# LayerNorm, dynamic time-warping alignment to context, and a quantized feed-forward block

A Trainium2 kernel in raw Bass, and a series of changes to it. Each change is traced through the code, then its result is given.

The kernel normalizes each of eight token batches and forms distances to 77 context rows with tensor-engine matmuls, then sends the costs through DRAM into a skewed layout on 128 partitions. The vector engine runs the time-warping recurrence as one scan per diagonal step, and the vector and tensor engines walk the path back through `walked` and `bank[6]`. The path selects context rows that are added to `X`, and a second normalization feeds two matmul layers whose operands are rounded to integer grids and held in bf16. Large SBUF buffers are reused through views: `wqb`, for example, is `ybuf` seen as bf16. Each engine has its own program, and named semaphores with explicit counts order every exchange between engines and with the DMAs issued by the sync and scalar engines.

## The inputs

The reference program's inputs, by name, type and shape:

~~~text
x: float32 [8, 512, 512]
ctx_1024: float32 [8, 77, 512]
L0_ffn_w1: float32 [2048, 512]
L0_ffn_b1: float32 [2048]
L0_ffn_w2: float32 [512, 2048]
L0_ffn_b2: float32 [512]
~~~

## The kernel

This version passes the check below.

~~~python
import concourse.bass as bass
from concourse import mybir
from concourse.alu_op_type import AluOpType as ALU
from contextlib import ExitStack
ACT = mybir.ActivationFunctionType
AX = mybir.AxisListType.X
F32 = mybir.dt.float32
BF16 = mybir.dt.bfloat16
P = 128
B, S, D = 8, 512, 512
T = 77
FF = 2048
Q = S // P
K = D // P
NF = FF // P
NT = B * Q
BIG = 1.0e30
EPS_LN = 1.0e-5
EPS_Q = 1.0e-8
MAGIC = 12582912.0
TWO23 = 8388608.0
C = P // B
CW = S // C + 1
SK = T + C - 1
RW = CW + 1
LAST = S - 1 - (C - 1) * CW
PAD = C * CW
DIAG = 40.0
OUT = 128.0
def constants(np):
    import ml_dtypes
    p = np.arange(P)
    c = RW - np.arange(RW, dtype=np.float32)
    step = np.eye(P) + np.where((p[:, None] // C == p[None, :] // C) & (p[:, None] == p[None, :] + 1), 1 / OUT, 0)
    first = np.where(p % C == 0, 0, BIG)
    begin = np.where(p % C == C - 1, RW - 1 - LAST, 0)
    return {
        "identity": np.eye(P, dtype=np.float32),
        "identity_bf": np.eye(P).astype(ml_dtypes.bfloat16),
        "walk_step": step.astype(ml_dtypes.bfloat16),
        "codes": np.broadcast_to(np.concatenate([c, c + DIAG]), (P, 2 * RW)).astype(np.float32).copy(),
        "ends": np.stack([first, begin], 1).astype(np.float32),
    }
def build(nc, x, ctx_in, w1, b1, w2, b2, identity, identity_bf, walk_step, codes_in, ends_in, out):
    with ExitStack() as stack:
        def sb(name, shape, dt=F32):
            return stack.enter_context(nc.sbuf_tensor(name, shape, dt))
        def sem(name):
            return stack.enter_context(nc.semaphore(name))
        big = sb("big", [P, 4 * NF * S])
        xq_store = sb("xq_store", [P, NF * S])
        w1q_store = sb("w1q_store", [P, 2 * Q * S])
        w2q_store = sb("w2q_store", [P, 2 * Q * S])
        ctx_rows = sb("ctx_rows", [P, B, D])
        ybuf = sb("ybuf", [P, 4, 512])
        ident = sb("ident", [P, P])
        identb = sb("identb", [P, P], BF16)
        walk = sb("walk", [P, P], BF16)
        codes = sb("codes", [P, 2 * RW])
        ends = sb("ends", [P, 2])
        stats = sb("stats", [P, Q, 6])
        mv = sb("mv", [P, Q, 2])
        small = sb("small", [P, 8, Q])
        aa = sb("aa", [P, B])
        tiny = sb("tiny", [P, 1])
        magic = sb("magic", [P, 1])
        walked = sb("walked", [P, SK], BF16)
        wcodes = sb("wcodes", [P, 4, SK], BF16)
        span = sb("span", [P, 2, P])
        rmax = sb("rmax", [P, Q])
        ymax = sb("ymax", [P, NT + 4])
        wsc = sb("wsc", [P, 3, 20])
        bcol = sb("bcol", [P, NF])
        aff = sb("aff", [P, 6, NF])
        qrow = sb("qrow", [1, 8])
        qsc = sb("qsc", [P, 2, 2])
        onesr = sb("onesr", [1, P])
        hmax = sb("hmax", [P, B * 4])
        x2_dram = nc.dram_tensor("x2_dram", (B, P, Q, D), F32, kind="Internal").ap()
        h_dram = nc.dram_tensor("h_dram", (4, P, NF * S), F32, kind="Internal").ap()
        cost_dram = nc.dram_tensor("cost_dram", (B, C * (SK + 1) * CW), F32, kind="Internal").ap()
        s2_dram = nc.dram_tensor("s2_dram", (K, P), F32, kind="Internal").ap()
        half = 2 * NF * S
        X = big[:, 0:half].rearrange("p (b q d) -> p b q d", b=B, q=Q)
        Y2T = big[:, half:2 * half].rearrange("p (b k s) -> p b k s", b=B, k=K)
        H = big[:, :].rearrange("p (n f s) -> p n f s", n=4, f=NF)
        o = half
        R = big[:, o:o + (SK + 2) * RW]
        o += (SK + 2) * RW
        M = big[:, o:o + SK * RW]
        o += SK * RW
        COST = big[:, o:o + SK * CW]
        o += SK * CW
        L = big[:, o:o + SK * RW]
        o += SK * RW
        F = big[:, o:o + SK * RW]
        o += SK * RW
        assert o <= 2 * half
        ctxT = F[:, 0:K * B * T].rearrange("p (k n) -> p k n", k=K)
        dist = [z[:, 0:4 * PAD].rearrange("p (n s) -> p n s", n=4) for z in (R, M)]
        bbw = R[:, 4 * PAD:4 * PAD + 2 * Q * T].rearrange("p (n q i) -> p n q i", n=2, q=Q)
        tail = big[:, 2 * half - 2048:2 * half]
        spans = [tail[0:T, 264 * n:264 * n + 264].bitcast(BF16) for n in range(2)]
        path = [tail[0:T, 528 + 528 * n:528 + 528 * n + PAD] for n in range(2)]
        RAW = xq_store[:, :].rearrange("p (n s) -> p n s", n=NF)
        XQ = xq_store[:, :].bitcast(BF16).rearrange("p (b k s) -> p b k s", b=B, k=K)
        HQ = xq_store[:, :].bitcast(BF16).rearrange("p (n f s) -> p n f s", n=2, f=NF)
        Y = w1q_store[:, :].rearrange("p (n q d) -> p n q d", n=2, q=Q)
        YT = w2q_store[:, :].rearrange("p (n k s) -> p n k s", n=2, k=K)
        W1 = w1q_store[:, :].bitcast(BF16).rearrange("p (k f) -> p k f", k=K)
        W2 = w2q_store[:, :].bitcast(BF16).rearrange("p (f d) -> p f d", f=NF)
        XB = w1q_store[:, :].rearrange("p (n q d) -> p n q d", n=2, q=Q)
        s2row = ctx_rows[:, 0, :]
        b2row = ctx_rows[:, 1, :]
        brow = [ctx_rows[:, 2 + n, :] for n in range(6)]
        wqb = ybuf[:, :, :].rearrange("p n s -> p (n s)").bitcast(BF16).rearrange("p (n s) -> p n s", n=8)
        bank = [stack.enter_context(nc.psum_tensor(f"bank{n}", [P, 512], F32)) for n in range(8)]
        s_dve = sem("s_dve")
        s_const = sem("s_const")
        s_ctx = sem("s_ctx")
        s_x = [sem(f"s_xin{b}") for b in range(B)]
        s_raw = [sem(f"s_raw{n}") for n in range(3)]
        s_zero = sem("s_zero")
        s_gz = sem("s_gz")
        s_gw = [sem(f"s_gw{n}") for n in range(2)]
        s_cost = sem("s_cost")
        s_tiny = sem("s_tiny")
        s_wmax = sem("s_wmax")
        s_ctp = sem("s_ctp")
        s_ctc = sem("s_ctc")
        s_var = sem("s_var")
        s_sd = sem("s_sd")
        s_y = sem("s_y")
        s_ytp = sem("s_ytp")
        s_ytc = sem("s_ytc")
        s_bb = sem("s_bb")
        s_d = sem("s_d")
        s_d2 = sem("s_d2")
        s_s0 = sem("s_s0")
        s_rc = sem("s_rc")
        s_c = sem("s_c")
        s_v = sem("s_v")
        s_wt = sem("s_wt")
        s_wq = sem("s_wq")
        s_wtp = sem("s_wtp")
        s_wtc = sem("s_wtc")
        s_dp = sem("s_dp")
        s_look = sem("s_look")
        s_step = sem("s_step")
        s_dsk = sem("s_dsk")
        s_dskp = sem("s_dskp")
        s_ab = sem("s_ab")
        s_path = sem("s_path")
        s_ex = sem("s_ex")
        s_x2 = sem("s_x2")
        s_nb = sem("s_nb")
        s_y2 = sem("s_y2")
        s_y2p = sem("s_y2p")
        s_y2c = sem("s_y2c")
        s_spill = sem("s_spill")
        s_mx = sem("s_mx")
        s_mxp = sem("s_mxp")
        s_qr = sem("s_qr")
        s_qb = sem("s_qb")
        s_qs = sem("s_qs")
        s_xt = sem("s_xt")
        s_xq = sem("s_xq")
        s_aff = sem("s_aff")
        s_l1 = sem("s_l1")
        s_h = sem("s_h")
        s_hm = sem("s_hm")
        s_hsp = [sem(f"s_hsp{n}") for n in range(4)]
        s_hre = [sem(f"s_hre{n}") for n in range(4)]
        s_ht = sem("s_ht")
        s_hq = sem("s_hq")
        s_xb = [sem(f"s_xb{n}") for n in range(2)]
        s_xbb = sem("s_xbb")
        s_l2 = sem("s_l2")
        s_o = sem("s_o")
        s_sum = sem("s_sum")
        s_out = [sem(f"s_out{n}") for n in range(2)]
        s_s2w = sem("s_s2w")
        s_s2r = sem("s_s2r")
        s_b1 = sem("s_b1")
        s_rows = sem("s_rows")
        block = stack.enter_context(nc.Block())
        x_v = x.rearrange("b (q p) d -> b p q d", p=P)
        out_v = out.rearrange("b (q p) d -> b p q d", p=P)
        w1_v = w1.rearrange("(n p) d -> p n d", p=P)
        w2_v = w2.rearrange("(n p) (h f) -> p n h f", p=P, h=4)
        order = [4, 5, 6, 7, 0, 1, 2, 3]
        @block.sync
        def _(sp):
            sp.dma_start(ctx_rows[0:T, :, :], ctx_in.rearrange("b i d -> i b d")).then_inc(s_ctx, 16)
            for dst, src in ((ident, identity), (identb, identity_bf), (walk, walk_step), (codes, codes_in),
                             (ends, ends_in)):
                sp.dma_start(dst[:, :], src).then_inc(s_const, 16)
            sp.dma_start(X[:, 0, :, :], x_v[0]).then_inc(s_x[0], 16)
            sp.dma_start(RAW.rearrange("p (n h) s -> p n h s", n=4), w2_v).then_inc(s_raw[0], 16)
            for b in range(1, 4):
                sp.dma_start(X[:, b, :, :], x_v[b]).then_inc(s_x[b], 16)
            sp.wait_ge(s_wmax, 1)
            sp.dma_start(RAW, w1_v).then_inc(s_raw[1], 16)
            for b in range(4, B):
                sp.dma_start(X[:, b, :, :], x_v[b]).then_inc(s_x[b], 16)
            with nc.allow_non_contiguous_dma(reason="2048 words, off the critical path"):
                sp.dma_start(bcol[:, :], b1.rearrange("(n p) -> p n", p=P)).then_inc(s_b1, 16)
            sp.wait_ge(s_zero, 1)
            for b in range(B):
                sp.dma_start(cost_dram[b, 0:C * SK * CW].rearrange("(c t) -> c t", c=C),
                             COST[C * b:C * b + C, :]).then_inc(s_gz, 16)
            sp.dma_start(cost_dram[:, C * SK * CW:].rearrange("b (o n) -> (b o) n", o=1),
                         COST[0:B, 0:C * CW]).then_inc(s_gz, 16)
            sp.wait_ge(s_gz, 16 * (B + 1))
            for b in range(B):
                sp.wait_ge(s_c, b + 1)
                skewed = cost_dram[b].rearrange("(c z) -> c z", c=C)[:, 0:T * CW]
                sp.dma_start(skewed.rearrange("c (i j) -> i c j", j=CW),
                             dist[b % 2][0:T, 3, :].rearrange("i (c j) -> i c j", j=CW)).then_inc(s_gw[b % 2], 16)
            for n in range(2):
                sp.wait_ge(s_gw[n], 16 * B // 2)
            for b in range(B):
                sp.dma_start(COST[C * b:C * b + C, :],
                             cost_dram[b, 0:C * SK * CW].rearrange("(c t) -> c t", c=C)).then_inc(s_cost, 16)
            sp.wait_ge(s_wq, NF)
            sp.dma_start(RAW.rearrange("p (n h) s -> p n h s", n=4), w2_v).then_inc(s_raw[2], 16)
            for b in range(B):
                sp.wait_ge(s_x2, (b + 1) * Q)
                sp.dma_start(x2_dram[b], X[:, b, :, :]).then_inc(s_spill, 16)
            sp.wait_ge(s_s2w, 16)
            sp.wait_ge(s_ex, B * Q)
            sp.dma_start(s2row, s2_dram.rearrange("n (o p) -> o (n p)", o=1).broadcast_to([P, D])).then_inc(s_s2r, 16)
            sp.dma_start(brow[0], b2.rearrange("(o n) -> o n", o=1).broadcast_to([P, D])).then_inc(s_s2r, 16)
            for n in range(4):
                for g in range(4):
                    sp.wait_ge(s_h, n * NF + 4 * g + 4)
                    sp.dma_start(h_dram[n, :, g * 2048:g * 2048 + 2048],
                                 H[:, n, 4 * g:4 * g + 4, :]).then_inc(s_hsp[n], 16)
            for i in range(B):
                if i == 0:
                    sp.wait_ge(s_spill, 16 * B)
                    sp.wait_ge(s_l1, B * NF)
                if i >= 2:
                    sp.wait_ge(s_out[i % 2], 16 * (i // 2))
                sp.dma_start(XB[:, i % 2, :, :], x2_dram[order[i]]).then_inc(s_xb[i % 2], 16)
                if i < 4:
                    for g in range(4):
                        sp.wait_ge(s_hq, 4 * i + g + 1)
                        if g == 0:
                            sp.wait_ge(s_hsp[i], 64)
                        sp.dma_start(H[:, i, 4 * g:4 * g + 4, :],
                                     h_dram[i, :, g * 2048:g * 2048 + 2048]).then_inc(s_hre[i], 16)
                if i >= 1:
                    sp.wait_ge(s_sum, Q * i)
                    sp.dma_start(out_v[order[i - 1]], XB[:, (i - 1) % 2, :, :]).then_inc(s_out[(i - 1) % 2], 16)
            sp.wait_ge(s_sum, Q * B)
            sp.dma_start(out_v[order[B - 1]], XB[:, (B - 1) % 2, :, :]).then_inc(s_out[(B - 1) % 2], 16)
            sp.wait_ge(s_out[0], 16 * B // 2)
            sp.wait_ge(s_out[1], 16 * B // 2)
        @block.gpsimd
        def _(pool):
            g = nc.gpsimd
            g.memset(COST, 0.0).then_inc(s_zero, 1)
            g.memset(tiny[:, :], 1e-30).then_inc(s_tiny, 1)
            g.memset(onesr[:, :], 1.0).then_inc(s_tiny, 1)
            g.memset(magic[:, :], MAGIC).then_inc(s_tiny, 1)
            for n in range(2):
                g.memset(dist[n][0:T, 3, S:PAD], BIG).then_inc(s_tiny, 1)
            pool.wait_ge(s_tiny, 5)
            for b in range(B):
                t = dist[b % 2][0:T]
                pool.wait_ge(s_rc, b + 1)
                g.tensor_tensor(t[:, 2, 0:S], t[:, 0, 0:S], t[:, 2, 0:S], ALU.mult).then_inc(s_v, 1)
                pool.wait_ge(s_v, b + 1)
                if b >= 2:
                    pool.wait_ge(s_gw[b % 2], 16 * (b // 2))
                g.tensor_tensor(t[:, 3, 0:S], t[:, 1, 0:S], t[:, 2, 0:S], ALU.add).then_inc(s_c, 1)
            for n in range(2 * NF):
                pool.wait_ge(s_wt, n + 1)
                if n >= 8:
                    pool.wait_ge(s_wtp, n - 7)
                g.tensor_scalar(wqb[:, n % 8, :], RAW[:, n % NF, :], MAGIC, 127.0, ALU.subtract,
                                ALU.min).then_inc(s_wq, 1)
            for b in range(B):
                pool.wait_ge(s_ab, b + 1)
                if b >= 2:
                    pool.wait_ge(s_ex, Q * (b - 1))
                g.tensor_tensor(path[b % 2], spans[0], spans[1], ALU.mult).then_inc(s_path, 1)
            pool.wait_ge(s_rows, 1)
            for i in range(B):
                pool.wait_ge(s_xb[i % 2], 16 * (i // 2 + 1))
                for q in range(Q):
                    g.tensor_tensor(XB[:, i % 2, q, :], XB[:, i % 2, q, :], b2row, ALU.add).then_inc(s_xbb, 1)
                for q in range(Q):
                    n = i * Q + q
                    pool.wait_ge(s_xbb, n + 1)
                    pool.wait_ge(s_o, n + 1)
                    g.tensor_tensor(XB[:, i % 2, q, :], XB[:, i % 2, q, :], ybuf[:, q, :], ALU.add).then_inc(s_sum, 1)
        @block.scalar
        def _(act):
            a = nc.scalar
            ID = ACT.Identity
            for n in range(2 * K):
                act.wait_ge(s_ctp, n + 1)
                k, h = n // 2, n % 2
                a.activation(ctxT[:, k, 4 * T * h:4 * T * h + 4 * T], bank[n % 4][:, 0:4 * T], ID).then_inc(s_ctc, 1)
            def roots(b):
                act.wait_ge(s_var, b + 1)
                a.activation(small[:, 1, :], small[:, 0, :], ACT.Sqrt).then_inc(s_sd, 1)
            def costs(b):
                t = dist[b % 2][0:T]
                act.wait_ge(s_d, b + 1)
                if b >= 2:
                    act.wait_ge(s_c, b - 1)
                a.activation(t[:, 0, 0:S], bank[4 + b % 2][0:T, :], ACT.Relu, bias=aa[0:T, b:b + 1],
                             scale=-2.0).then_inc(s_d2, 1)
                act.wait_ge(s_d2, b + 1)
                a.activation(t[:, 1, 0:S], t[:, 0, 0:S], ACT.Sqrt, bias=tiny[0:T, :]).then_inc(s_s0, 1)
            act.wait_ge(s_tiny, 5)
            act.wait_ge(s_bb, B)
            roots(0)
            for b in range(B):
                if b >= 2:
                    act.wait_ge(s_d, b - 1)
                for k in range(K):
                    act.wait_ge(s_ytp, b * K + k + 1)
                    a.activation(YT[:, b % 2, k, :], bank[k][:, :], ID).then_inc(s_ytc, 1)
                if b + 1 < B:
                    roots(b + 1)
                if b >= 1:
                    costs(b - 1)
            costs(B - 1)
            for n in range(2 * NF + 2):
                if n < 2 * NF:
                    if n == 0:
                        act.wait_ge(s_wmax, 3)
                    if n == NF:
                        act.wait_ge(s_raw[2], 16)
                    col = n if n < NF else NF + (n - NF) // 4
                    a.activation(RAW[:, n % NF, :], RAW[:, n % NF, :], ID, bias=magic[:, :],
                                 scale=wsc[:, 2, col:col + 1]).then_inc(s_wt, 1)
                m = n - 2
                if m >= 0:
                    act.wait_ge(s_wtp, m + 1)
                    src = bank[m % 2][:, 0:256].bitcast(BF16).rearrange("p (k f) -> p k f", k=4)
                    if m < NF:
                        dst = W1[:, :, m * P:m * P + P]
                    else:
                        dt_, h = (m - NF) // 4, (m - NF) % 4
                        dst = W2[:, 4 * h:4 * h + 4, dt_ * P:dt_ * P + P]
                    a.activation(dst, src, ID).then_inc(s_wtc, 1)
            with nc.allow_non_contiguous_dma(reason="512 words, off the critical path"):
                act.dma_start(s2_dram.rearrange("n p -> p n"), wsc[:, 1, NF:NF + 4]).then_inc(s_s2w, 16)
            for b in range(B):
                act.wait_ge(s_var, B + b + 1)
                a.activation(small[:, 1, :], small[:, 0, :], ACT.Sqrt).then_inc(s_sd, 1)
                act.wait_ge(s_nb, b + 1)
                if b >= 1:
                    act.wait_ge(s_y2p, K * b)
                for q in range(Q):
                    a.activation(ybuf[:, q, :], X[:, b, q, :], ID, bias=small[:, 6, q:q + 1],
                                 scale=small[:, 5, q:q + 1]).then_inc(s_y2, 1)
                for k in range(K):
                    act.wait_ge(s_y2p, b * K + k + 1)
                    a.activation(Y2T[:, b, k, :], bank[k][:, :], ID).then_inc(s_y2c, 1)
            def tokens_up(b):
                a.activation(Y2T[:, b, :, :], Y2T[:, b, :, :], ID, bias=magic[:, :],
                             scale=qsc[:, 0, 1:2]).then_inc(s_xt, 1)
            act.wait_ge(s_qs, 1)
            act.wait_ge(s_y2c, B * K)
            for b in range(B):
                tokens_up(b)
            act.wait_ge(s_aff, 1)
            act.wait_ge(s_spill, 16 * B)
            for n in range(B):
                if n == 2:
                    act.wait_ge(s_xq, B)
                for f in range(NF):
                    if n >= 4 and f == 0:
                        act.wait_ge(s_hsp[n - 4], 64)
                    act.wait_ge(s_l1, n * NF + f + 1)
                    if n >= 4 and f % 4 == 0:
                        act.wait_ge(s_hm, (n - 4) * 4 + f // 4 + 1)
                    a.activation(H[:, n % 4, f, :], bank[f % 8][:, :], ACT.Relu, bias=aff[:, 1, f:f + 1],
                                 scale=aff[:, 0, f:f + 1]).then_inc(s_h, 1)
            act.wait_ge(s_qs, 2)
            for i in range(B):
                for g in range(4):
                    if i >= 4:
                        act.wait_ge(s_hre[i - 4], 64)
                    a.activation(H[:, i % 4, 4 * g:4 * g + 4, :], H[:, i % 4, 4 * g:4 * g + 4, :], ID,
                                 bias=magic[:, :], scale=qsc[:, 1, 1:2]).then_inc(s_ht, 1)
        @block.vector
        def _(dve):
            v = nc.vector
            chain = [0]
            def link(ins):
                chain[0] += 1
                ins.then_inc(s_dve, 1)
                dve.wait_ge(s_dve, chain[0])
            def scales(at, n):
                link(v.tensor_scalar(wsc[:, 1, at:at + n], wsc[:, 0, at:at + n], EPS_Q, 1.0 / 127.0, ALU.max, ALU.mult))
                v.reciprocal(wsc[:, 2, at:at + n], wsc[:, 1, at:at + n]).then_inc(s_wmax, 1)
            def moments(b, src, last):
                for q in range(Q):
                    v.bn_stats(stats[:, q, :], src[:, q, :]).then_inc(s_dve, 1)
                chain[0] += Q
                dve.wait_ge(s_dve, chain[0])
                for q in range(Q):
                    v.bn_aggr(mv[:, q, :], stats[:, q, :]).then_inc(s_dve, 1)
                chain[0] += Q
                dve.wait_ge(s_dve, chain[0])
                v.tensor_scalar(small[:, 0, :], mv[:, :, 1], EPS_LN, None, ALU.add).then_inc(s_var, 1)
                dve.wait_ge(s_sd, last)
                link(v.reciprocal(small[:, 2, :], small[:, 1, :]))
                link(v.tensor_tensor(small[:, 3, :], small[:, 2, :], small[:, 2, :], ALU.mult))
                link(v.tensor_tensor(small[:, 3, :], small[:, 3, :], small[:, 0, :], ALU.mult))
                link(v.tensor_scalar(small[:, 3, :], small[:, 3, :], -0.5, 1.5, ALU.mult, ALU.add))
            dve.wait_ge(s_ctx, 16)
            for b in range(B):
                if b >= 2:
                    dve.wait_ge(s_bb, b - 1)
                v.tensor_tensor_reduce(dist[0][0:T, b % 2, 0:S], ctx_rows[0:T, b, :], ctx_rows[0:T, b, :], 1.0, 0.0,
                                       ALU.mult, ALU.add, aa[0:T, b:b + 1]).then_inc(s_bb, 1)
            def weights_max(n):
                dve.wait_ge(s_raw[n], 16)
                if n == 0:
                    link(v.tensor_reduce(wsc[:, 0, NF:NF + 4], RAW.rearrange("p (n h) s -> p n (h s)", n=4), AX,
                                         ALU.max, apply_absolute_value=True))
                    scales(NF, 4)
                else:
                    link(v.tensor_reduce(wsc[:, 0, 0:NF], RAW, AX, ALU.max, apply_absolute_value=True))
                    scales(0, NF)
            def after_costs(b):
                t = dist[b % 2][0:T]
                dve.wait_ge(s_s0, b + 1)
                v.reciprocal(t[:, 2, 0:S], t[:, 1, 0:S]).then_inc(s_rc, 1)
            for b in range(B):
                dve.wait_ge(s_x[b], 16)
                moments(b, X[:, b, :, :], b + 1)
                link(v.tensor_tensor(small[:, 5, :], small[:, 2, :], small[:, 3, :], ALU.mult))
                link(v.tensor_tensor(small[:, 4, :], small[:, 5, :], small[:, 5, :], ALU.mult))
                link(v.tensor_tensor(small[:, 4, :], small[:, 4, :], mv[:, :, 1], ALU.mult))
                if b >= 2:
                    dve.wait_ge(s_d, b - 1)
                v.tensor_scalar(bbw[:, b % 2, :, :], small[:, 4, :].unsqueeze(2).broadcast_to([P, Q, T]), -0.5 * D,
                                None, ALU.mult).then_inc(s_bb, 1)
                if b >= 2:
                    dve.wait_ge(s_ytp, K * (b - 1))
                for q in range(Q):
                    v.tensor_scalar(Y[:, b % 2, q, :], X[:, b, q, :], mv[:, q, 0:1], small[:, 5, q:q + 1],
                                    ALU.subtract, ALU.mult).then_inc(s_y, 1)
                dve.wait_ge(s_y, Q * (b + 1))
                if b == 1:
                    weights_max(0)
                if b == 5:
                    weights_max(1)
                if b >= 2:
                    after_costs(b - 2)
            after_costs(B - 2)
            after_costs(B - 1)
            v.memset(wsc[:, 0, 0:1], 0.0).then_inc(s_wmax, 1)
            def row(t, a, n):
                return R[:, t * RW + a:t * RW + a + n]
            left = [C * (i // C) + (i % C - 1) % C for i in range(32)]
            for n in range(2):
                dve.wait_ge(s_gw[n], 16 * B // 2)
            link(v.memset(R[:, 0:2 * RW], BIG))
            link(v.tensor_copy(R[:, 0:1], ends[:, 0:1]))
            v.memset(L, 0.0).then_inc(s_dve, 1)
            v.memset(F, OUT).then_inc(s_dve, 1)
            chain[0] += 2
            v.tensor_tensor(M[:, 0:CW], row(0, 1, CW), row(0, 0, CW), ALU.min).then_inc(s_dp, 1)
            dve.wait_ge(s_cost, 16 * B)
            for t in range(SK):
                dve.wait_ge(s_dp, 1 + 3 * t)
                v.tensor_tensor_scan(row(t + 1, 1, CW), M[:, t * CW:t * CW + CW], COST[:, t * CW:t * CW + CW],
                                     row(t + 1, 0, 1), ALU.min, ALU.add).then_inc(s_dp, 1)
                dve.wait_ge(s_dp, 2 + 3 * t)
                if t + 1 < SK:
                    v.tensor_tensor(M[:, (t + 1) * CW:(t + 2) * CW], row(t + 1, 1, CW), row(t + 1, 0, CW),
                                    ALU.min).then_inc(s_dp, 1)
                    v.stream_shuffle(row(t + 2, 0, 1), row(t + 1, CW, 1), left).then_inc(s_dp, 1)
            dve.wait_ge(s_dp, 2 + 3 * (SK - 1))
            dve.wait_ge(s_dve, chain[0])
            R3 = R.rearrange("p (t j) -> p t j", j=RW)
            M3 = M[:, 0:SK * CW].rearrange("p (t j) -> p t j", j=CW)
            L3 = L.rearrange("p (t j) -> p t j", j=RW)
            F3 = F.rearrange("p (t j) -> p t j", j=RW)
            v.tensor_tensor(L3[:, :, 1:RW], R3[:, 1:SK + 1, 0:CW], M3, ALU.is_lt).then_inc(s_dve, 1)
            v.tensor_tensor(F3[:, :, 1:RW], R3[:, 0:SK, 0:CW], R3[:, 0:SK, 1:RW], ALU.is_le).then_inc(s_dve, 1)
            chain[0] += 2
            dve.wait_ge(s_dve, chain[0])
            link(v.scalar_tensor_tensor(out=F3[:, :, 1:RW], in0=F3[:, :, 1:RW], scalar=DIAG + 1,
                                        in1=codes[:, 1:RW].unsqueeze(1).broadcast_to([P, SK, CW]),
                                        op0=ALU.mult, op1=ALU.add))
            link(v.scalar_tensor_tensor(out=F3[:, :, 1:RW], in0=L3[:, :, 1:RW], scalar=0.0, in1=F3[:, :, 1:RW],
                                        op0=ALU.is_equal, op1=ALU.mult))
            link(v.tensor_tensor_scan(M, L, F, OUT, ALU.mult, ALU.add))
            N3 = M.rearrange("p (t j) -> p t j", j=RW)
            both = codes[:, :].rearrange("p (n j) -> p n j", n=2)
            junk = F[:, 0:2 * RW].rearrange("p (n j) -> p n j", n=2)
            for n in range(SK):
                t = SK - 1 - n
                if n:
                    dve.wait_ge(s_step, n)
                at = ends[:, 1:2] if n == 0 else bank[6][:, t:t + 1]
                v.scalar_tensor_tensor(out=junk, in0=both, scalar=at,
                                       in1=N3[:, t, :].unsqueeze(1).broadcast_to([P, 2, RW]), op0=ALU.is_equal,
                                       op1=ALU.mult, accum_out=walked[:, t:t + 1]).then_inc(s_look, 1)
            dve.wait_ge(s_look, SK)
            link(v.tensor_copy(wcodes[:, 0, SK - 1:SK], ends[:, 1:2]))
            link(v.tensor_copy(wcodes[:, 0, 0:SK - 1], bank[6][:, 0:SK - 1]))
            link(v.tensor_scalar(wcodes[:, 1, :], wcodes[:, 0, :], DIAG + 0.5, -DIAG, ALU.is_ge, ALU.mult))
            link(v.tensor_tensor(wcodes[:, 2, :], wcodes[:, 0, :], wcodes[:, 1, :], ALU.add))
            link(v.tensor_scalar(wcodes[:, 1, :], walked[:, :], DIAG + 0.5, -DIAG - 1, ALU.is_ge, ALU.mult))
            v.tensor_tensor(wcodes[:, 3, :], walked[:, :], wcodes[:, 1, :], ALU.add).then_inc(s_dsk, 1)
            dve.wait_ge(s_dskp, 1)
            link(v.tensor_copy(span[0:T, :, :], bank[7][0:T, 0:2 * P].rearrange("p (n c) -> p n c", n=2)))
            def on_path(b):
                c3 = codes[0:T, 1:RW].unsqueeze(1).broadcast_to([T, C, CW])
                sp3 = span[0:T, :, :].rearrange("p n (c b) -> p n b c", b=B)
                if b >= 1:
                    dve.wait_ge(s_path, b)
                for n, op in ((0, ALU.is_ge), (1, ALU.is_le)):
                    ins = v.tensor_tensor(spans[n].rearrange("p (c j) -> p c j", c=C), c3,
                                          sp3[:, n, b, :].unsqueeze(2).broadcast_to([T, C, CW]), op)
                ins.then_inc(s_ab, 1)
            on_path(0)
            for b in range(B):
                if b + 1 < B:
                    on_path(b + 1)
                for q in range(Q):
                    n = b * Q + q
                    dve.wait_ge(s_ex, n + 1)
                    v.tensor_tensor_reduce(X[:, b, q, :], bank[4 + n % 4][:, :], X[:, b, q, :], 1.0, -3.0e38, ALU.add,
                                           ALU.max, rmax[:, q:q + 1]).then_inc(s_x2, 1)
                dve.wait_ge(s_x2, Q * (b + 1))
                if b >= 1:
                    dve.wait_ge(s_y2, Q * b)
                moments(b, X[:, b, :, :], B + b + 1)
                link(v.tensor_tensor(small[:, 5, :], small[:, 2, :], small[:, 3, :], ALU.mult))
                v.scalar_tensor_tensor(out=small[:, 6, :], in0=mv[:, :, 0], scalar=-1.0, in1=small[:, 5, :],
                                       op0=ALU.mult, op1=ALU.mult).then_inc(s_nb, 1)
                link(v.tensor_tensor(small[:, 4, :], rmax[:, :], mv[:, :, 0], ALU.subtract))
                link(v.tensor_tensor(ymax[:, b * Q:b * Q + Q], small[:, 4, :], small[:, 5, :], ALU.mult))
            def step_size(n, src):
                v.tensor_reduce(ymax[:, NT + n:NT + n + 1], src, AX, ALU.max).then_inc(s_mx, 1)
                dve.wait_ge(s_mxp, n + 1)
                link(v.tensor_reduce(qrow[:, 0:1], bank[7][0:1, 0:P], AX, ALU.max))
                link(v.tensor_scalar(qrow[:, 1:2], qrow[:, 0:1], EPS_Q, 1.0 / 255.0, ALU.max, ALU.mult))
                v.reciprocal(qrow[:, 2:3], qrow[:, 1:2]).then_inc(s_qr, 1)
                dve.wait_ge(s_qb, n + 1)
                v.tensor_copy(qsc[:, n, :], bank[6][:, 0:2]).then_inc(s_qs, 1)
                dve.wait_ge(s_qs, n + 1)
            def on_grid(dst, bias, scale, t):
                link(v.reciprocal(t[0], scale))
                link(v.tensor_tensor(t[0], bias, t[0], ALU.mult))
                link(v.scalar_tensor_tensor(out=t[1], in0=t[0], scalar=-1.0, in1=t[0], op0=ALU.mult, op1=ALU.max))
                link(v.tensor_scalar(t[2], t[1], TWO23, TWO23, ALU.add, ALU.subtract))
                link(v.tensor_tensor(t[3], t[1], t[2], ALU.subtract))
                link(v.scalar_tensor_tensor(out=t[3], in0=t[1], scalar=TWO23, in1=t[3], op0=ALU.is_ge, op1=ALU.mult))
                link(v.tensor_tensor(t[2], t[2], t[3], ALU.add))
                link(v.tensor_scalar(t[0], t[0], 0.0, 2.0, ALU.is_ge, ALU.mult))
                link(v.scalar_tensor_tensor(out=t[2], in0=t[0], scalar=-1.0, in1=t[2], op0=ALU.add, op1=ALU.mult))
                v.tensor_tensor(dst, t[2], scale, ALU.mult).then_inc(s_aff if dst is not b2row else s_rows, 1)
            step_size(0, ymax[:, 0:NT])
            def tokens_down(b):
                dve.wait_ge(s_xt, b + 1)
                v.tensor_scalar(XQ[:, b, :, :], Y2T[:, b, :, :], MAGIC, 0.0, ALU.subtract, ALU.max).then_inc(s_xq, 1)
            dve.wait_ge(s_wtp, 2 * NF)
            tokens_down(0)
            link(v.tensor_scalar(aff[:, 0, :], wsc[:, 1, 0:NF], qsc[:, 0, 0:1], None, ALU.mult))
            dve.wait_ge(s_b1, 16)
            on_grid(aff[:, 1, :], bcol[:, :], aff[:, 0, :], [aff[:, 2 + i, :] for i in range(4)])
            for b in range(1, B):
                tokens_down(b)
            for n in range(B * 4):
                dve.wait_ge(s_h, 4 * n + 4)
                tb, g = n // 4, n % 4
                v.tensor_reduce(hmax[:, n:n + 1], H[:, tb % 4, 4 * g:4 * g + 4, :].rearrange("p f s -> p (f s)"), AX,
                                ALU.max).then_inc(s_hm, 1)
            dve.wait_ge(s_hm, B * 4)
            step_size(1, hmax[:, :])
            dve.wait_ge(s_s2r, 32)
            def hidden(i):
                for g in range(4):
                    dve.wait_ge(s_ht, 4 * i + g + 1)
                    if i >= 2 and g == 0:
                        dve.wait_ge(s_l2, Q * (i - 1))
                    v.tensor_scalar(HQ[:, i % 2, 4 * g:4 * g + 4, :], H[:, i % 4, 4 * g:4 * g + 4, :], MAGIC, 255.0,
                                    ALU.subtract, ALU.min).then_inc(s_hq, 1)
            hidden(0)
            link(v.tensor_scalar(s2row, s2row, qsc[:, 1, 0:1], None, ALU.mult))
            on_grid(b2row, brow[0], s2row, brow[1:5])
            for i in range(B):
                if i + 1 < B:
                    hidden(i + 1)
                for q in range(Q):
                    n = i * Q + q
                    dve.wait_ge(s_l2, n + 1)
                    if n >= 4:
                        dve.wait_ge(s_sum, n - 3)
                    v.tensor_tensor(ybuf[:, q, :], bank[n % 4][:, :], s2row, ALU.mult).then_inc(s_o, 1)
        @block.tensor
        def _(pe):
            t = nc.tensor
            pe.wait_ge(s_ctx, 16)
            pe.wait_ge(s_const, 80)
            for n in range(2 * K):
                k, h = n // 2, n % 2
                if n >= 4:
                    pe.wait_ge(s_ctc, n - 3)
                for j in range(4):
                    last = t.transpose(bank[n % 4][:, T * j:T * j + T],
                                       ctx_rows[0:T, 4 * h + j, k * P:k * P + P], ident[0:T, 0:T])
                last.then_inc(s_ctp, 1)
            def turn(b):
                for k in range(K):
                    if b == 0 and k == 0:
                        pe.wait_ge(s_ctc, 2 * K)
                    if b >= 1:
                        pe.wait_ge(s_ytc, (b - 1) * K + k + 1)
                    for q in range(Q):
                        if k == 0:
                            pe.wait_ge(s_y, b * Q + q + 1)
                        last = t.transpose(bank[k][:, q * P:q * P + P], Y[:, b % 2, q, k * P:k * P + P], ident[:, :])
                    last.then_inc(s_ytp, 1)
            def distances(b):
                d = bank[4 + b % 2][0:T, :]
                pe.wait_ge(s_ytc, (b + 1) * K)
                if b >= 2:
                    pe.wait_ge(s_d2, b - 1)
                pe.wait_ge(s_bb, B + b + 1)
                for k in range(K):
                    t.matmul(d, ctxT[:, k, b * T:b * T + T], YT[:, b % 2, k, :], start=(k == 0), stop=False)
                for q in range(Q):
                    last = t.matmul(d[:, q * P:q * P + P], bbw[:, b % 2, q, :], ident[:, :], start=False,
                                    stop=(q == Q - 1))
                last.then_inc(s_d, 1)
            for b in range(B):
                turn(b)
                if b >= 1:
                    distances(b - 1)
            distances(B - 1)
            for n in range(2 * NF):
                pe.wait_ge(s_wq, n + 1)
                if n == 0:
                    pe.wait_ge(s_ytc, B * K)
                if n >= 2:
                    pe.wait_ge(s_wtc, n - 1)
                dst = bank[n % 2][:, 0:256].bitcast(BF16)
                for k in range(4):
                    last = t.transpose(dst[:, k * P:k * P + P], wqb[:, n % 8, k * P:k * P + P], identb[:, :])
                last.then_inc(s_wtp, 1)
            for n in range(SK - 1):
                c = SK - 1 - n
                pe.wait_ge(s_look, n + 1)
                t.matmul(bank[6][:, c - 1:c], walk[:, :], walked[:, c:c + 1], start=True, stop=True).then_inc(s_step, 1)
            pe.wait_ge(s_dsk, 1)
            for n in range(2):
                for c in range(C):
                    last = t.matmul(bank[7][0:T, n * P + c * B:n * P + c * B + B], wcodes[:, 2 + n, c:c + T],
                                    identb[:, c:c + C * (B - 1) + 1:C], start=True, stop=True)
            last.then_inc(s_dskp, 1)
            def gather(b):
                pe.wait_ge(s_path, b + 1)
                for q in range(Q):
                    n = b * Q + q
                    if n == 0:
                        pe.wait_ge(s_d2, B)
                    if n >= 2:
                        pe.wait_ge(s_x2, n - 1)
                    t.matmul(bank[4 + n % 4][:, :], path[b % 2][:, q * P:q * P + P], ctx_rows[0:T, b, :],
                             start=True, stop=True).then_inc(s_ex, 1)
            def turn2(b):
                for k in range(K):
                    if b == 0 and k == 0:
                        pe.wait_ge(s_wtc, 2 * NF)
                    if b >= 1:
                        pe.wait_ge(s_y2c, (b - 1) * K + k + 1)
                    for q in range(Q):
                        if k == 0:
                            pe.wait_ge(s_y2, b * Q + q + 1)
                        last = t.transpose(bank[k][:, q * P:q * P + P], ybuf[:, q, k * P:k * P + P], ident[:, :])
                    last.then_inc(s_y2p, 1)
            gather(0)
            for b in range(B):
                if b + 1 < B:
                    gather(b + 1)
                turn2(b)
            def spread(n):
                pe.wait_ge(s_mx, n + 1)
                t.transpose(bank[7][0:1, 0:P], ymax[:, NT + n:NT + n + 1], ident[:, :]).then_inc(s_mxp, 1)
                pe.wait_ge(s_qr, n + 1)
                t.matmul(bank[6][:, 0:2], onesr[:, :], qrow[:, 1:3], start=True, stop=True).then_inc(s_qb, 1)
            pe.wait_ge(s_x2, B * Q)
            spread(0)
            pe.wait_ge(s_qs, 1)
            pe.wait_ge(s_y2c, B * K)
            for b in range(B):
                pe.wait_ge(s_xq, b + 1)
                for f in range(NF):
                    n = b * NF + f
                    if n >= 8:
                        pe.wait_ge(s_h, n - 7)
                    for k in range(K):
                        last = t.matmul(bank[f % 8][:, :], W1[:, k, f * P:f * P + P], XQ[:, b, k, :],
                                        start=(k == 0), stop=(k == K - 1))
                    last.then_inc(s_l1, 1)
            pe.wait_ge(s_h, B * NF)
            spread(1)
            for i in range(B):
                for q in range(Q):
                    n = i * Q + q
                    if n >= 4:
                        pe.wait_ge(s_o, n - 3)
                    for f in range(NF):
                        if q == 0 and f % 4 == 0:
                            pe.wait_ge(s_hq, 4 * i + f // 4 + 1)
                        last = t.matmul(bank[n % 4][:, :], HQ[:, i % 2, f, q * P:q * P + P], W2[:, f, :],
                                        start=(f == 0), stop=(f == NF - 1))
                    last.then_inc(s_l2, 1)
_INS = ["x", "ctx_1024", "L0_ffn_w1", "L0_ffn_b1", "L0_ffn_w2", "L0_ffn_b2"]
def kernel(**inputs):
    import numpy as np
    import concourse.bacc as bacc
    from concourse.bass_utils import run_bass_kernel_spmd as run
    nc = bacc.Bacc("TRN2", target_bir_lowering=False, num_devices=1, dynamic_dma_scratch_size=1024)
    arrays, args = {}, []
    for name in _INS:
        arrays[f"in_{name}"] = np.ascontiguousarray(inputs[name])
    for name, a in constants(np).items():
        arrays[f"const_{name}"] = a
    for name, a in arrays.items():
        args.append(nc.dram_tensor(name, a.shape, mybir.dt.from_np(a.dtype), kind="ExternalInput").ap())
    out = nc.dram_tensor("out_0", (B, S, D), F32, kind="ExternalOutput").ap()
    build(nc, *args, out)
    r = run(nc, [arrays], core_ids=[0])
    return r.results[0]["out_0"]
~~~

## The check

Each version is built for the chip and then run in the instruction-level simulator with its race detector on. The run must end, and the outputs must be finite and agree with the reference within bounds. A version can fail by a data race (a PSUM bank conflict among them), a semaphore race, a deadlock, NaN or inf, wrong values, a read of memory that it has not written, or a refusal by the build. The simulator fills memory that was never written with NaN and refuses most reads of bytes that still belong to an earlier tile.

## Change 1, to the kernel above

~~~diff
--- before.py
+++ after.py
@@ -28,7 +28,6 @@
 DIAG = 40.0
 OUT = 128.0
 def constants(np):
-    import ml_dtypes
     p = np.arange(P)
     c = RW - np.arange(RW, dtype=np.float32)
     step = np.eye(P) + np.where((p[:, None] // C == p[None, :] // C) & (p[:, None] == p[None, :] + 1), 1 / OUT, 0)
@@ -36,12 +35,11 @@
     begin = np.where(p % C == C - 1, RW - 1 - LAST, 0)
     return {
         "identity": np.eye(P, dtype=np.float32),
-        "identity_bf": np.eye(P).astype(ml_dtypes.bfloat16),
-        "walk_step": step.astype(ml_dtypes.bfloat16),
+        "walk_step": step.astype(np.float32),
         "codes": np.broadcast_to(np.concatenate([c, c + DIAG]), (P, 2 * RW)).astype(np.float32).copy(),
         "ends": np.stack([first, begin], 1).astype(np.float32),
     }
-def build(nc, x, ctx_in, w1, b1, w2, b2, identity, identity_bf, walk_step, codes_in, ends_in, out):
+def build(nc, x, ctx_in, w1, b1, w2, b2, identity, walk_step, codes_in, ends_in, out):
     with ExitStack() as stack:
         def sb(name, shape, dt=F32):
             return stack.enter_context(nc.sbuf_tensor(name, shape, dt))
@@ -192,9 +190,9 @@
         @block.sync
         def _(sp):
             sp.dma_start(ctx_rows[0:T, :, :], ctx_in.rearrange("b i d -> i b d")).then_inc(s_ctx, 16)
-            for dst, src in ((ident, identity), (identb, identity_bf), (walk, walk_step), (codes, codes_in),
-                             (ends, ends_in)):
-                sp.dma_start(dst[:, :], src).then_inc(s_const, 16)
+            for dst, src in ((ident[:, :], identity), (ybuf[:, 0, 0:P], walk_step), (codes[:, :], codes_in),
+                             (ends[:, :], ends_in)):
+                sp.dma_start(dst, src).then_inc(s_const, 16)
             sp.dma_start(X[:, 0, :, :], x_v[0]).then_inc(s_x[0], 16)
             sp.dma_start(RAW.rearrange("p (n h) s -> p n h s", n=4), w2_v).then_inc(s_raw[0], 16)
             for b in range(1, 4):
@@ -266,7 +264,10 @@
             g.memset(magic[:, :], MAGIC).then_inc(s_tiny, 1)
             for n in range(2):
                 g.memset(dist[n][0:T, 3, S:PAD], BIG).then_inc(s_tiny, 1)
-            pool.wait_ge(s_tiny, 5)
+            pool.wait_ge(s_const, 64)
+            g.tensor_copy(identb[:, :], ident[:, :]).then_inc(s_tiny, 1)
+            g.tensor_copy(walk[:, :], ybuf[:, 0, 0:P]).then_inc(s_tiny, 1)
+            pool.wait_ge(s_tiny, 7)
             for b in range(B):
                 t = dist[b % 2][0:T]
                 pool.wait_ge(s_rc, b + 1)
@@ -316,7 +317,7 @@
                              scale=-2.0).then_inc(s_d2, 1)
                 act.wait_ge(s_d2, b + 1)
                 a.activation(t[:, 1, 0:S], t[:, 0, 0:S], ACT.Sqrt, bias=tiny[0:T, :]).then_inc(s_s0, 1)
-            act.wait_ge(s_tiny, 5)
+            act.wait_ge(s_tiny, 7)
             act.wait_ge(s_bb, B)
             roots(0)
             for b in range(B):
@@ -606,7 +607,7 @@
         def _(pe):
             t = nc.tensor
             pe.wait_ge(s_ctx, 16)
-            pe.wait_ge(s_const, 80)
+            pe.wait_ge(s_const, 64)
             for n in range(2 * K):
                 k, h = n // 2, n % 2
                 if n >= 4:
~~~

The change drops the two bf16 constant inputs, loads walk_step as fp32 into ybuf[:, 0, 0:P], and has gpsimd cast ident and that staging area into identb and walk, with the s_const and s_tiny counts adjusted. Two things are to be checked: whether every tensor-engine read of identb and walk is ordered after the casts, and whether ybuf[:, 0, 0:P] keeps walk_step until its cast has read it.

The tensor engine first reads `identb` in the weight transposes, behind `pe.wait_ge(s_wq, n + 1)`; its reads of `walk` come later in the same program. Only gpsimd raises `s_wq`, in instructions that stand after `pool.wait_ge(s_tiny, 7)`. The increments of `s_tiny` are three memsets of `tiny`, `onesr` and `magic`, two pad memsets in `dist`, and one per cast, seven in all, so that wait needs both casts complete. The casts stand behind `s_const` at 64, and four loads of 16 make exactly 64, so every load has landed. Both counts are full totals and can be reached, also for the scalar and tensor engines. The values 0, 1 and 1/128 are exact in bf16.

`ybuf[:, 0, 0:P]` is written by the `walk_step` load, and `wqb` views the same bytes. Gpsimd's first `wqb` write comes after `pool.wait_ge(s_tiny, 7)`. The scalar engine writes `ybuf` only after waits on `s_wtp`, which follow `s_wq`. The vector engine writes it after `s_l2`. The staged values survive until the cast.

Verdict: it passes the check.

Result: the version passed the check.

## Change 2, to the kernel above

~~~diff
--- before.py
+++ after.py
@@ -266,7 +266,10 @@
             g.memset(magic[:, :], MAGIC).then_inc(s_tiny, 1)
             for n in range(2):
                 g.memset(dist[n][0:T, 3, S:PAD], BIG).then_inc(s_tiny, 1)
-            pool.wait_ge(s_tiny, 5)
+            pool.wait_ge(s_const, 64)
+            g.tensor_copy(identb[:, :], ident[:, :]).then_inc(s_tiny, 1)
+            g.tensor_copy(walk[:, :], ybuf[:, 0, 0:P]).then_inc(s_tiny, 1)
+            pool.wait_ge(s_tiny, 7)
             for b in range(B):
                 t = dist[b % 2][0:T]
                 pool.wait_ge(s_rc, b + 1)
~~~

The change makes gpsimd wait for s_const at 64, copy ident into identb and ybuf[:, 0, 0:P] into walk with an increment of s_tiny each, and then wait for s_tiny at 7. Two things are to be checked: whether s_const at 64 orders the loads of ident, identb and walk before the copies, and whether ybuf[:, 0, 0:P] has been written when the copy into walk reads it.

The sync engine raises `s_const` with five loads, into `ident`, `identb`, `walk`, `codes` and `ends`, each adding 16, for a total of 80. The new `pool.wait_ge(s_const, 64)` asks for four of the five. The Trainium skill's page "DMA: Bandwidth & Descriptors" states that completion is not FIFO per issuing engine and that an intermediate count does not tell which bytes have landed.

So 64 can come from the first four loads, or from the last four while `ident` is still in flight. The wait does not fix which. When it passes, the copy may read `ident` before its load has landed, or write `identb` or `walk` while the load of that buffer is still writing. The semaphore race lies on this wait, and a chip is exposed to it too.

`ybuf[:, 0, 0:P]` has no writer this early: `walk_step` is loaded straight into `walk`, and the `wqb` writes and the later stores to `ybuf` all follow. The copy into `walk` would read unwritten memory, a second fault. It is met second because that copy follows the wait in gpsimd's program.

Verdict: it fails with a semaphore race.

Result: the version failed with a semaphore race.

~~~text
SemaphoreRace: Pool (I-240) waits for semaphore $101 s_const >= 64, which can be met by SP (I-53) (incremented it to 16), SP (I-54) (incremented it to 32), SP (I-55) (incremented it to 48), SP (I-56) (incremented it to 64) and also by SP (I-54) (incremented it to 32), SP (I-55) (incremented it to 48), SP (I-56) (incremented it to 64), SP (I-57) (incremented it to 80): on hardware the wait may pass after either.
~~~

## Change 3, on top of change 1

~~~diff
--- before.py
+++ after.py
@@ -317,7 +317,7 @@
                              scale=-2.0).then_inc(s_d2, 1)
                 act.wait_ge(s_d2, b + 1)
                 a.activation(t[:, 1, 0:S], t[:, 0, 0:S], ACT.Sqrt, bias=tiny[0:T, :]).then_inc(s_s0, 1)
-            act.wait_ge(s_tiny, 7)
+            act.wait_ge(s_tiny, 5)
             act.wait_ge(s_bb, B)
             roots(0)
             for b in range(B):
~~~

The change lowers the count of s_tiny for which the scalar engine waits before roots(0) from 7 to 5, while gpsimd still increments it seven times. Two things are to be checked: whether a count of 5 can be reached only by the five memsets that fill tiny, onesr, magic and dist, and whether nothing the scalar engine does after this wait relies on it for identb or walk.

Gpsimd's seven increments of `s_tiny` stand in this order: the memsets of `tiny`, `onesr` and `magic`, two memsets of `dist[n][0:T, 3, S:PAD]`, then the copies into `identb` and `walk`. The Trainium skill's page "GPSIMD Engine Reference" states that an instruction completes when all eight cores are done. Its TensorE page calls each core a strict FIFO. No copy can therefore complete before the five memsets ahead of it, and a count of 5 means exactly those memsets. `tiny` and `magic` are ready when the scalar engine reads them.

No scalar instruction reads `identb` or `walk`. The remaining contact is `ybuf`, which stages `walk_step`: the scalar engine writes it in `a.activation(ybuf[:, q, :], ...)`. Before that loop it has waited on `s_wtp` up to 32. The tensor engine raises `s_wtp` after `s_wq`, and gpsimd raises `s_wq` only after its own `pool.wait_ge(s_tiny, 7)`. The copy out of `ybuf` is complete by then, and the tensor engine's reads of `identb` and `walk` follow the same `s_wq`.

Verdict: it passes the check.

Result: the version passed the check.
